# A change to a kernel

A Trainium2 kernel in raw Bass. Each change is traced through the code before it is run; then its result is given, and at the end why.

## The inputs

The reference program's inputs, by name, type and shape:

~~~text
x: float32 [4, 256, 128]
ctx_768: float32 [4, 256, 96]
L0_xattn_wq1: float32 [128, 1024]
L0_xattn_wk1: float32 [128, 1024]
L0_xattn_wv1: float32 [128, 1024]
L0_xattn_wo1: float32 [1024, 128]
L0_xattn_bo1: float32 [128]
L0_xattn_g1: float32 [128]
L0_xattn_b1: float32 [128]
L0_xattn_wq2: float32 [128, 1024]
L0_xattn_wk2: float32 [96, 1024]
L0_xattn_wv2: float32 [96, 1024]
L0_xattn_wo2: float32 [1024, 128]
L0_xattn_bo2: float32 [128]
L0_xattn_g2: float32 [128]
L0_xattn_b2: float32 [128]
L0_xattn_w_ff1: float32 [128, 1024]
L0_xattn_b_ff1: float32 [1024]
L0_xattn_w_ff2: float32 [512, 128]
L0_xattn_b_ff2: float32 [128]
L0_xattn_g3: float32 [128]
L0_xattn_b3: float32 [128]
L1_xattn_Wq1: float32 [128, 1024]
L1_xattn_Wk1: float32 [128, 1024]
L1_xattn_Wv1: float32 [128, 1024]
L1_xattn_Wo1: float32 [1024, 128]
L1_xattn_bo1: float32 [128]
L1_xattn_Wq2: float32 [128, 1024]
L1_xattn_Wk2: float32 [96, 1024]
L1_xattn_Wv2: float32 [96, 1024]
L1_xattn_Wo2: float32 [1024, 128]
L1_xattn_bo2: float32 [128]
L1_xattn_Wp: float32 [128, 1024]
L1_xattn_bp: float32 [1024]
L1_xattn_W2: float32 [512, 128]
L1_xattn_b2: float32 [128]
L1_xattn_g1: float32 [128]
L1_xattn_be1: float32 [128]
L1_xattn_g2: float32 [128]
L1_xattn_be2: float32 [128]
L1_xattn_g3: float32 [128]
L1_xattn_be3: float32 [128]
~~~

## The kernel

This version passes the check below. Parts that the changes do not touch are left out, as marked.

~~~python
from contextlib import ExitStack
import concourse.bass as bass
from concourse import mybir
F32 = mybir.dt.float32
F32R = mybir.dt.float32r
I32 = mybir.dt.int32
ACT = mybir.ActivationFunctionType
ALU = mybir.AluOpType
AX = mybir.AxisListType
P = 128
EPS = 1e-5
RSQRT_MAGIC = 1597463007.0
NEWTON_STEPS = 3
LN_LINKS = 4 + 3 * NEWTON_STEPS + 1
def transformer_kernel(nc, x, ctx, wq, wk_self, wv_self, wk_cross, wv_cross, wo, w_up, w_down,
                       columns, rows, out):
    batches, seq, width = x.shape
# ... lines 18 to 20 left out
    head_dim = 64
    pairs = inner // P
    tokens = batches * seq
    tiles = tokens // P
    halves = 2
    half = tokens // halves
    tiles_half = tiles // halves
    seq_tiles = seq // P
    units = batches * 2
    hidden = w_down.shape[1]
    hidden_tiles = hidden // P
    scale = float(head_dim) ** -0.5
    v_chunks = tiles * inner // 512
    n_cols = columns.shape[1] // layers
    G = {"self": 0, "cross": 2, "mlp": 4}
    B_UP = 6
    ROW = {"self": 0, "cross": 1, "mlp": 2}
    ATT = {"self": 0, "cross": 1}
    LN = {"self": 0, "cross": 1, "mlp": 2}
    assert width == P and seq == 256 and tokens == 1024 and units == 8 and pairs == 8
    with ExitStack() as stack:
        def sb(name, shape, dt=F32):
            return stack.enter_context(nc.sbuf_tensor(name, shape, dt))
        def sem(name):
            return stack.enter_context(nc.semaphore(name))
# ... lines 46 to 58 left out
        h_full = sb("h_full", [P, tokens])
        h_hi = sb("h_hi", [P, tokens], F32R)
        h_lo = sb("h_lo", [P, tokens], F32R)
        ctx_rows = sb("ctx_rows", [P, tiles, ctx_width])
        ctx_hi = sb("ctx_hi", [P, tokens], F32R)
        ctx_lo = sb("ctx_lo", [P, tokens], F32R)
# ... lines 65 to 67 left out
        wo_sb = sb("wo_sb", [P, pairs, width])
        w_down_sb = sb("w_down_sb", [P, hidden_tiles, width])
        wv_hi = sb("wv_hi", [P, inner], F32R)
        wv_lo = sb("wv_lo", [P, inner], F32R)
        wp_hi = sb("wp_hi", [P, 2, P], F32R)
        wp_lo = sb("wp_lo", [P, 2, P], F32R)
# ... lines 74 to 81 stand in the diff
        probs = sb("probs", [P, 4, seq_tiles, seq])
        row_sum = sb("row_sum", [P, 4, seq_tiles])
        inv_sum = sb("inv_sum", [P, 4, seq_tiles])
# ... lines 85 to 91 stand in the diff
        turn_bank = [bank("turn0"), bank("turn1")]
        pv_bank = [bank("pv0"), bank("pv1")]
        proj_bank = [bank("proj0"), bank("proj1")]
        up_bank = turn_bank + proj_bank
        x_loaded, ctx_loaded, cols_loaded, rows_loaded = (
            sem("x_loaded"), sem("ctx_loaded"), sem("cols_loaded"), sem("rows_loaded"))
        wv_loaded, wqk_loaded, wo_loaded = sem("wv_loaded"), sem("wqk_loaded"), sem("wo_loaded")
        w_up_loaded, w_down_loaded = sem("w_up_loaded"), sem("w_down_loaded")
        out_stored = sem("out_stored")
        v_pair_copied = [sem("v_pair_copied0"), sem("v_pair_copied1")]
        zeroed, ident_ready = sem("zeroed"), sem("ident_ready")
        ctx_turned, ctx_hi_ready, ctx_ready = sem("ctx_turned"), sem("ctx_hi_ready"), sem("ctx_ready")
        wv_split, pair_split, w_up_split = sem("wv_split"), sem("pair_split"), sem("w_up_split")
        v_made, qk_made = sem("v_made"), sem("qk_made")
        wo_used, w_down_used = sem("wo_used"), sem("w_down_used")
        pool_link = sem("pool_link")
        row_added = sem("row_added")
        ln_link, ln_turned, h_full_ready, h_ready = (
# ... lines 110 to 118 stand in the diff
            sem("up_made"), sem("gate_made"), sem("gate_done"), sem("up_out"))
        hidden_done_pool, hidden_done_dve = sem("hidden_done_pool"), sem("hidden_done_dve")
        def att_n(L, kind):
            return L * 2 + ATT[kind]
        def pair_n(L, kind, i):
            return L * (2 * pairs) + (ATT[kind] * pairs + i)
# ... lines 125 to 130 stand in the diff
            return turned_out_dve, n * len(by_dve) + (by_dve.index(u) + 1)
        v_by_dve = tuple(j for j in range(v_chunks // 2, v_chunks) if j % 2)
        v_by_act = tuple(j for j in range(v_chunks) if j not in v_by_dve)
        def v_out_by(n, j):
            if j in v_by_dve:
                return v_out_dve, n * len(v_by_dve) + (v_by_dve.index(j) + 1)
            return v_out_act, n * len(v_by_act) + (v_by_act.index(j) + 1)
# ... lines 138 to 144 left out
        def half_cols(c):
            return slice(c * half, (c + 1) * half)
        def half_tiles(c):
            return range(c * tiles_half, (c + 1) * tiles_half)
        pool_held, pe_held, act_held, dve_held, sp_held = (
            sem("pool_held"), sem("pe_held"), sem("act_held"), sem("dve_held"), sem("sp_held"))
        def v_chunk(j):
            c, part, t = j // (2 * tiles_half), j // tiles_half % 2, j % tiles_half
            return c * tiles_half + t, slice(part * 512, (part + 1) * 512)
        def v_part(j):
            t, at = v_chunk(j)
            return v_sb[:, t, at]
        block = stack.enter_context(nc.Block())
        @block.sync
        def _(sp):
            sp.dma_start(x_sb[:], x.rearrange("b (t p) d -> p (b t) d", p=P)).then_inc(x_loaded, 16)
            def load_attention(L, kind):
# ... lines 162 to 164 left out
                sp.wait_ge(wv_split, n * 2 + 1)
                sp.dma_start(wv_raw[0:k_rows, :], wv[bass.ds(L, 1)].rearrange("a p n -> (a p) n")
                             ).then_inc(wv_loaded, 16)
                sp.wait_ge(pair_split, n * pairs + 1)
                sp.dma_start(wq_raw[:], wq[bass.ds(n, 1)].rearrange("a p n -> (a p) n")
                             ).then_inc(wqk_loaded, 16)
                sp.dma_start(wk_raw[0:k_rows, :], wk[bass.ds(L, 1)].rearrange("a p n -> (a p) n")
                             ).then_inc(wqk_loaded, 16)
# ... lines 173 to 195 stand in the diff
                sp.dma_start(w_up_raw[:], w_up[bass.ds(L, 1)].rearrange("a p n -> (a p) n")
                             ).then_inc(w_up_loaded, 16)
# ... lines 198 to 206 stand in the diff
        @block.gpsimd
        def _(pool):
            pool.dma_start(rows_all[:], rows.rearrange("a n -> (a n)").partition_broadcast(P)
                           ).then_inc(rows_loaded, 16)
            pool.memset(ident[:], 0.0).then_inc(zeroed, 1)
# ... lines 212 to 216 left out
            def split(hi, lo, raw, link, done):
                pool.tensor_copy(hi, raw).then_inc(pool_link, 1)
                pool.wait_ge(pool_link, link)
                return pool.tensor_tensor(lo, raw, hi.bitcast(F32), ALU.subtract).then_inc(done, 1)
            links_att = 2 + 2 * pairs
            links_layer = 2 * links_att + 1
            def split_pair(L, kind, i):
                k_rows = P if kind == "self" else ctx_width
                link = L * links_layer + (ATT[kind] * links_att + 2) + i * 2
                pool.wait_ge(qk_made, pair_n(L, kind, i) * 4 + 1)
                pool.sem_inc(pool_held, 1)
                at = bass.ds(i * P, P)
                pool.tensor_copy(wp_hi[:, 0, :], wq_raw[:, at]).then_inc(pool_link, 1)
                pool.tensor_copy(wp_hi[0:k_rows, 1, :], wk_raw[0:k_rows, at]).then_inc(pool_link, 1)
                pool.wait_ge(pool_link, link + 2)
                pool.sem_inc(pool_held, 1)
                pool.tensor_tensor(wp_lo[:, 0, :], wq_raw[:, at], wp_hi[:, 0, :].bitcast(F32), ALU.subtract)
                pool.tensor_tensor(wp_lo[0:k_rows, 1, :], wk_raw[0:k_rows, at],
                                   wp_hi[0:k_rows, 1, :].bitcast(F32), ALU.subtract).then_inc(pair_split, 1)
            def add_row(L, kind, c):
                pool.wait_ge(ln_link, ln_n(L, kind, c) * LN_LINKS + LN_LINKS)
                pool.sem_inc(pool_held, 1)
                row = rows_all[:, bass.ds(L * (3 * width) + ROW[kind] * width, width)]
# ... lines 240 to 245 stand in the diff
                pool.wait_ge(wv_loaded, (n + 1) * 16)
                pool.wait_ge(v_made, n * v_chunks + 1)
                pool.sem_inc(pool_held, 1)
                for part in range(2):
                    at = slice(part * 512, (part + 1) * 512)
                    split(wv_hi[0:k_rows, at], wv_lo[0:k_rows, at], wv_raw[0:k_rows, at],
                          L * links_layer + (ATT[kind] * links_att + part + 1), wv_split)
                pool.wait_ge(wqk_loaded, (n + 1) * 32)
# ... lines 254 to 261 stand in the diff
                attention(L, "cross")
                pool.wait_ge(w_up_loaded, (L + 1) * 16)
                pool.wait_ge(w_down_used, L * halves + 1)
                pool.sem_inc(pool_held, 1)
                split(w_up_hi[:], w_up_lo[:], w_up_raw[:], (L + 1) * links_layer, w_up_split)
                for c in range(halves):
                    add_row(L, "mlp", c)
                    for f in range(gated_by_pool):
                        j = c * hidden_tiles + f
                        pool.wait_ge(up_out, L * (halves * gated_by_pool) + (c * gated_by_pool + f + 1))
                        pool.tensor_tensor(hidden_t[:, f, half_cols(c)], hidden_t[:, f, half_cols(c)],
                                           gate[:, j % 4, :], ALU.mult).then_inc(hidden_done_pool, 1)
        @block.tensor
        def _(pe):
            def product(out_ap, st, mv):
                nc.tensor.matmul(out_ap, st[1], mv[0], start=True, stop=False)
                nc.tensor.matmul(out_ap, st[0], mv[1], start=False, stop=False)
                return nc.tensor.matmul(out_ap, st[0], mv[0], start=False, stop=True)
            def turn_norm(L, kind, c):
                pe.wait_ge(ln_link, ln_n(L, kind, c) * LN_LINKS + LN_LINKS)
                for j, t in enumerate(half_tiles(c)):
                    last = nc.tensor.transpose(pv_bank[c][:, j * P:(j + 1) * P], xn[:, t, :], ident[:])
                last.then_inc(ln_turned, 1)
            def project_v(L, kind, chunks):
                k_rows, s_hi, s_lo = (P, h_hi, h_lo) if kind == "self" else (ctx_width, ctx_hi, ctx_lo)
                n = att_n(L, kind)
                for j in chunks:
                    t, to = v_chunk(j)
                    if j == 0 or j == tiles_half:
                        pe.wait_ge(wv_split, n * 2 + (2 + j // tiles_half))
                    if j >= 2:
                        pe.wait_ge(*v_out_by(n, j - 2))
                    at = slice(t * P, (t + 1) * P)
                    product(turn_bank[j % 2][:],
                            (s_hi[0:k_rows, at], s_lo[0:k_rows, at]),
                            (wv_hi[0:k_rows, to], wv_lo[0:k_rows, to])).then_inc(v_made, 1)
            def project_qk(kind, which, c, to_bank):
                k_rows, s_hi, s_lo = (P, h_hi, h_lo) if which == 0 or kind == "self" else (ctx_width, ctx_hi, ctx_lo)
                at = half_cols(c)
# ... lines 301 to 324 stand in the diff
                    pe.wait_ge(*turned_out_by(n - 1, units - 2))
                for kt in range(seq_tiles):
                    for s in range(seq_tiles):
                        m = nc.tensor.transpose(
                            turn_bank[u % 2][:, kt * seq + s * P:kt * seq + (s + 1) * P],
                            probs[:, u % 4, s, kt * P:(kt + 1) * P], ident[:])
                m.then_inc(turned, 1)
            def weigh(n, b):
                if b % 2 == 0:
# ... lines 334 to 340 stand in the diff
                        head = slice(hh * head_dim, (hh + 1) * head_dim)
                        m = nc.tensor.matmul(pv_bank[b % 2][head, 0:seq],
                                             v_pair[:, b * seq_tiles + kt, head],
                                             probs_t[:, (2 * b + hh) % 4, kt, :],
                                             start=(kt == 0), stop=(kt == seq_tiles - 1))
# ... lines 346 to 392 stand in the diff
            def last_units(L, kind, then):
                n = pair_n(L, kind, pairs - 1)
                turn(n, 5)
                project_out(L, kind, 0, (0, 1))
                turn(n, 6)
                weigh(n, 2)
                turn(n, 7)
                project_out(L, kind, 0, (2, 3))
                weigh(n, 3)
                project_out(L, kind, 1, (4, 5))
                project_out(L, kind, 1, (6,))
                turn_norm(L, then, 0)
                project_out(L, kind, 1, (7,))
# ... lines 406 to 411 stand in the diff
                    j = t % tiles_half
                    for i in range(pairs):
                        m = nc.tensor.matmul(score_bank[c][:, j * P:(j + 1) * P],
                                             heads_t[:, i, t * P:(t + 1) * P], wo_sb[:, i, :],
                                             start=(i == 0), stop=(i == pairs - 1))
                if some_tiles[-1] % tiles_half == tiles_half - 1:
                    m.then_inc(wo_used, 1)
            def attention(L, kind):
                n = att_n(L, kind)
                if kind == "self":
                    pe.wait_ge(h_ready, ln_n(L, kind, 0) + 1)
                project_v(L, kind, range(0, v_chunks // 2 - 2))
                pe.wait_ge(pair_split, n * pairs + 2)
                pe.wait_ge(h_ready, ln_n(L, kind, 0) + 1)
                project_qk(kind, 0, 0, 0)
                project_qk(kind, 1, 0, 1)
                project_v(L, kind, range(v_chunks // 2 - 2, v_chunks // 2))
                turn_norm(L, kind, 1)
                pair_body(L, kind, 0, False, True)
                pe.sem_inc(pe_held, 1)
                with pe.Fori(1, pairs - 1) as i:
                    pair_body(L, kind, i, True, True)
                pair_body(L, kind, pairs - 1, True, False)
                last_units(L, kind, "cross" if kind == "self" else "mlp")
            def project_up(L, c):
                n = L * (halves * hidden_tiles)
                pe.wait_ge(h_ready, ln_n(L, "mlp", c) + 1)
                for f in range(hidden_tiles):
                    j = c * hidden_tiles + f
                    for which, to in ((1, score_bank[j % 2]), (0, up_bank[j % 4])):
                        if which == 1 and c == 0 and f < 2:
                            pe.wait_ge(residual_done, L * (3 * halves) + halves + f + 1)
                        elif which == 1:
# ... lines 445 to 450 left out
                        at = slice(which * hidden + f * P, which * hidden + (f + 1) * P)
                        product(to[:], (w_up_hi[:, at], w_up_lo[:, at]),
                                (h_hi[:, half_cols(c)], h_lo[:, half_cols(c)])
                                ).then_inc((up_made, gate_made)[which], 1)
# ... lines 455 to 466 left out
            def mlp(L):
# ... lines 468 to 471 left out
                project_down(L, 0, half_tiles(0))
# ... lines 473 to 477 left out
            for credit in (v_made, qk_made, wo_used, w_down_used, pv_made):
                nc.tensor.transpose(pv_bank[0][:, 0:P], ident[:], ident[:]).then_inc(credit, 1)
            pe.wait_ge(ctx_loaded, 16)
            for c in range(halves):
                for j, t in enumerate(half_tiles(c)):
# ... lines 483 to 487 left out
            with pe.Fori(0, layers) as L:
                attention(L, "self")
                attention(L, "cross")
                mlp(L)
        @block.scalar
        def _(act):
            def load_table(func):
                nc.scalar.activation(table_scratch[:], cols[:, 0:1], func)
            def norm_full(L, kind, c):
                act.wait_ge(ln_turned, ln_n(L, kind, c) + 1)
                act.sem_inc(act_held, 1)
                for h in (h_hi, h_full):
                    m = nc.scalar.activation(h[:, half_cols(c)], pv_bank[c][:], ACT.Identity,
                                             bias=cols[:, bass.ds(L * n_cols + (G[kind] + 1), 1)],
                                             scale=cols[:, bass.ds(L * n_cols + G[kind], 1)])
                m.then_inc(h_full_ready, 1)
            def v_out(L, kind, chunks):
                n = att_n(L, kind)
                for j in chunks:
                    if j not in v_by_act:
                        continue
                    act.wait_ge(v_made, n * v_chunks + j + 2)
# ... lines 510 to 516 stand in the diff
                for s in range(seq_tiles):
                    m = nc.scalar.activation(probs[:, u % 4, s, :], score_bank[u % 2][:, s * seq:(s + 1) * seq],
                                             ACT.Exp, bias=neg_max[:, u % 4, s:s + 1],
                                             accum_out=row_sum[:, u % 4, s:s + 1])
                m.then_inc(exped, 1)
            def turned_out(n, u):
                act.wait_ge(turned, n * units + (u + 1))
                nc.scalar.activation(probs_t[:, u % 4, :, :].rearrange("p a b -> p (a b)"),
                                     turn_bank[u % 2][:], ACT.Copy).then_inc(turned_out_act, 1)
            def heads_t_out(n, i, b):
                act.wait_ge(pv_made, n * batches + (b + 2))
                act.sem_inc(act_held, 1)
                nc.scalar.activation(heads_t[:, bass.ds(i, 1), b * seq:(b + 1) * seq].rearrange("p a b -> p (a b)"),
# ... lines 530 to 566 stand in the diff
            def attention(L, kind):
                n = pair_n(L, kind, 0)
                norm_full(L, kind, 0)
                v_out(L, kind, range(0, v_chunks // 2 - 2))
                qk_high(n, 0, 0, 0, 0)
                qk_high(n, 1, 1, 0, 1)
                v_out(L, kind, range(v_chunks // 2 - 2, v_chunks // 2))
                norm_full(L, kind, 1)
                pair_body(L, kind, 0, False, True)
                with act.Fori(1, pairs - 1) as i:
                    pair_body(L, kind, i, True, True)
                pair_body(L, kind, pairs - 1, True, False)
                last = pair_n(L, kind, pairs - 1)
                turned_out(last, 6)
                heads_t_out(last, pairs - 1, 2)
                turned_out(last, 7)
                heads_t_out(last, pairs - 1, 3)
            act.dma_start(ctx_rows[:], ctx.rearrange("b (t p) d -> p (b t) d", p=P)).then_inc(ctx_loaded, 16)
            act.dma_start(cols[:], columns).then_inc(cols_loaded, 16)
            for c in range(halves):
                act.wait_ge(ctx_turned, c + 1)
                nc.scalar.activation(ctx_hi[0:ctx_width, half_cols(c)], turn_bank[c][0:ctx_width, :],
                                     ACT.Copy).then_inc(ctx_hi_ready, 1)
            act.wait_ge(cols_loaded, 16)
            with act.Fori(0, layers) as L:
                attention(L, "self")
                attention(L, "cross")
# ... lines 594 to 596 left out
                for j in range(halves * hidden_tiles):
# ... lines 598 to 603 left out
                    act.sem_inc(act_held, 1)
                    nc.scalar.activation(gate[:, j % 4, :], score_bank[j % 2][:], ACT.Gelu,
                                         bias=cols[:, bass.ds(L * n_cols + (B_UP + hidden_tiles + f), 1)]
                                         ).then_inc(gate_done, 1)
                    if f < gated_by_pool:
                        act.wait_ge(up_made, n + j + 1)
                        act.sem_inc(act_held, 1)
                        nc.scalar.activation(hidden_t[:, f, half_cols(c)], up_bank[j % 4][:], ACT.Identity,
                                             bias=cols[:, bass.ds(L * n_cols + (B_UP + f), 1)]
# ... lines 613 to 615 left out
        def _(dve):
            def norm_moments(L, kind, c):
                base = ln_n(L, kind, c) * LN_LINKS
                ts = half_tiles(c)
                h = slice(ts[0], ts[-1] + 1)
# ... lines 621 to 624 left out
                dve.sem_inc(dve_held, 1)
# ... lines 626 to 628 left out
            def norm_rstd(L, kind, c):
                base = ln_n(L, kind, c) * LN_LINKS
                ts = half_tiles(c)
                h = slice(ts[0], ts[-1] + 1)
                dve.wait_ge(ln_link, base + 2)
                nc.vector.tensor_scalar(half_var[:, h], mean_var[:, h, 1], -0.5, -0.5 * EPS, ALU.mult, ALU.add)
                nc.vector.tensor_scalar(var_eps[:, h], mean_var[:, h, 1], EPS, None, ALU.add).then_inc(ln_link, 1)
                dve.wait_ge(ln_link, base + 3)
                nc.vector.tensor_scalar(rstd[:, h].bitcast(I32), var_eps[:, h].bitcast(I32), -0.5, RSQRT_MAGIC,
                                        ALU.mult, ALU.add).then_inc(ln_link, 1)
                for k in range(NEWTON_STEPS):
                    dve.wait_ge(ln_link, base + 4 + 3 * k)
                    nc.vector.tensor_tensor(newton[:, h], rstd[:, h], rstd[:, h], ALU.mult).then_inc(ln_link, 1)
                    dve.wait_ge(ln_link, base + 5 + 3 * k)
                    nc.vector.tensor_tensor(newton[:, h], newton[:, h], half_var[:, h], ALU.mult).then_inc(ln_link, 1)
                    dve.wait_ge(ln_link, base + 6 + 3 * k)
                    nc.vector.scalar_tensor_tensor(out=rstd[:, h], in0=newton[:, h], scalar=1.5, in1=rstd[:, h],
                                                   op0=ALU.add, op1=ALU.mult).then_inc(ln_link, 1)
            def norm_scaled(L, kind, c):
                ts = half_tiles(c)
                dve.wait_ge(ln_link, ln_n(L, kind, c) * LN_LINKS + LN_LINKS - 1)
                for t in ts:
                    m = nc.vector.tensor_scalar(xn[:, t, :], x_sb[:, t, :], mean_var[:, t, 0:1], rstd[:, t:t + 1],
                                                ALU.subtract, ALU.mult)
# ... lines 653 to 657 left out
            def norm_low(L, kind, c):
                n = ln_n(L, kind, c)
                at = half_cols(c)
                dve.wait_ge(h_full_ready, n + 1)
                nc.vector.tensor_tensor(h_lo[:, at], h_full[:, at], h_hi[:, at].bitcast(F32),
                                        ALU.subtract).then_inc(h_ready, 1)
            def residual(L, stage, c, from_bank):
                n = L * (3 * halves) + LN[stage] * halves + c
                dve.wait_ge(row_added, n + 1)
                at = half_tiles(c)
                rows_c = x_sb[:, at[0]:at[-1] + 1, :].rearrange("p t d -> p (t d)")
                nc.vector.tensor_tensor(rows_c, from_bank[:], rows_c, ALU.add).then_inc(residual_done, 1)
                return n + 1
            def v_out(L, kind, chunks):
                n = att_n(L, kind)
                for j in chunks:
                    if j not in v_by_dve:
                        continue
                    dve.wait_ge(v_made, n * v_chunks + j + 2)
# ... lines 677 to 685 stand in the diff
                nc.vector.tensor_reduce(neg_max[:, u % 4, :],
                                        score_bank[u % 2][:].rearrange("p (s k) -> p s k", k=seq),
                                        AX.X, ALU.max, negate=True).then_inc(maxed, 1)
            def turned_out(n, u):
                dve.wait_ge(turned, n * units + (u + 1))
                nc.vector.tensor_copy(probs_t[:, u % 4, :, :].rearrange("p a b -> p (a b)"),
                                      turn_bank[u % 2][:]).then_inc(turned_out_dve, 1)
# ... lines 693 to 735 stand in the diff
            def attention(L, kind):
                n = pair_n(L, kind, 0)
                norm_low(L, kind, 0)
                if kind == "self":
                    norm_rows(L, kind, 1)
                else:
                    sum_then_norm(L, "self", "cross", 1)
                qk_low(n, 0, 0, 0, 0)
                qk_low(n, 1, 1, 0, 1)
                pair_body(L, kind, 0, False, True)
                with dve.Fori(1, pairs - 1) as i:
                    pair_body(L, kind, i, True, True)
                pair_body(L, kind, pairs - 1, True, False)
                last = pair_n(L, kind, pairs - 1)
                normalise(last, 7)
                turned_out(last, 5)
            def sum_then_norm(L, stage, then, c):
                dve.wait_ge(wo_used, att_n(L, stage) * halves + c + 2)
                done = residual(L, stage, c, score_bank[c])
                dve.wait_ge(residual_done, done)
                norm_rows(L, then, c)
            def gated(L, j):
# ... lines 758 to 761 left out
                nc.vector.scalar_tensor_tensor(out=hidden_t[:, f, half_cols(c)], in0=up_bank[j % 4][:],
                                               scalar=cols[:, bass.ds(L * n_cols + (B_UP + f), 1)],
                                               in1=gate[:, j % 4, :],
                                               op0=ALU.add, op1=ALU.mult).then_inc(hidden_done_dve, 1)
# ... lines 766 to 768 left out
            for c in range(halves):
                at = half_cols(c)
                dve.wait_ge(ctx_hi_ready, c + 1)
                nc.vector.tensor_tensor(ctx_lo[0:ctx_width, at], turn_bank[c][0:ctx_width, :],
                                        ctx_hi[0:ctx_width, at].bitcast(F32), ALU.subtract).then_inc(ctx_ready, 1)
            with dve.Fori(0, layers) as L:
                attention(L, "self")
                sum_then_norm(L, "self", "cross", 0)
                attention(L, "cross")
                sum_then_norm(L, "cross", "mlp", 0)
                norm_low(L, "mlp", 0)
                sum_then_norm(L, "cross", "mlp", 1)
# ... lines 781 to 784 left out
                done = residual(L, "mlp", 0, pv_bank[0])
                dve.wait_ge(residual_done, done)
# ... lines 787 to 792 left out
                done = residual(L, "mlp", 1, pv_bank[1])
                dve.wait_ge(residual_done, done)
# ... lines 795 to 802 left out
def kernel(**inputs):
# ... lines 804 to 835 left out
    out = nc.dram_tensor("out_0_dram", tuple(inputs["x"].shape), _mybir.dt.float32, kind="ExternalOutput").ap()
# ... lines 837 to 839 left out
~~~

## The check

Each version is built for the chip and then run in the instruction-level simulator with its race detector on. The run must end, and the outputs must be finite and agree with the reference within bounds. A version can fail by a data race, a semaphore race, a deadlock, NaN or inf, wrong values, a read of memory that it has not written, or a refusal by the build. The simulator fills memory that was never written with NaN and refuses most reads of bytes that still belong to an earlier tile. The race detector takes semaphore waits and drains, with what follows from them, as order. Queue order serves between TensorE's matmuls and transposes, except in the row-tile case below; on another engine it does not order a compute instruction's write after an earlier compute instruction's read, whatever the distance. It also counts as data races, when nothing orders them, two engines on one PSUM bank and 32-partition quadrant, reads included; two matmuls from different row tiles of one tiling mode into one bank and quadrant; and two Pool instructions in which different Q7 cores both read or both write the same 16 partitions, the cores being counted from each operand's start partition. A wait on an engine's compute instruction covers its earlier compute instructions. Most reads of SBUF or PSUM bytes last written under another tensor's name are refused, padding included.

## Change 1, to the kernel above

~~~diff
--- before.py
+++ after.py
@@ -74,8 +74,10 @@
         w_up_raw = sb("w_up_raw", [P, 2 * hidden])
         w_up_hi = sb("w_up_hi", [P, 2 * hidden], F32R)
         w_up_lo = sb("w_up_lo", [P, 2 * hidden], F32R)
-        qk_hi = [sb("q_hi", [P, tokens], F32R), sb("k_hi", [P, tokens], F32R)]
-        qk_lo = [sb("q_lo", [P, tokens], F32R), sb("k_lo", [P, tokens], F32R)]
+        q_hi = sb("q_hi", [P, half], F32R)
+        k_hi = sb("k_hi", [P, tokens], F32R)
+        qk_lo = [sb("q_lo", [P, half], F32R), sb("k_lo", [P, half], F32R)]
+        mixed = [sb("q_mixed", [P, 2, tokens], F32R), sb("k_mixed", [P, 2, tokens], F32R)]
         v_sb = sb("v_sb", [P, tiles, inner])
         v_pair = sb("v_pair", [P, tiles, P])
         neg_max = sb("neg_max", [P, 4, seq_tiles])
@@ -85,7 +87,7 @@
         probs_t = sb("probs_t", [P, 4, seq_tiles, seq])
         heads_t = sb("heads_t", [P, pairs, tokens])
         hidden_t = heads_t
-        gate = sb("gate", [P, 4, half])
+        gate = probs_t[:].rearrange("p u k q -> p u (k q)")
         credits = sb("credits", [P, 3])
         table_scratch = sb("table_scratch", [P, 1])
         score_bank = [bank("score0"), bank("score1")]
@@ -110,9 +112,12 @@
             sem("ln_link"), sem("ln_turned"), sem("h_full_ready"), sem("h_ready"))
         v_out_act, v_out_dve = sem("v_out_act"), sem("v_out_dve")
         qk_hi_out, qk_lo_out = sem("qk_hi_out"), sem("qk_lo_out")
+        mixed_copied = [[[sem(f"{w}_{part}_copied{hh}") for hh in range(2)] for part in ("high", "low")]
+                        for w in ("q", "k")]
         scored, maxed, exped, turned = sem("scored"), sem("maxed"), sem("exped"), sem("turned")
         turned_out_dve, turned_out_act = sem("turned_out_dve"), sem("turned_out_act")
-        pv_made, inverted, normed = sem("pv_made"), sem("inverted"), sem("normed")
+        pv_made, inverted = sem("pv_made"), sem("inverted")
+        normed_pool, normed_dve = sem("normed_pool"), sem("normed_dve")
         heads_out_done = sem("heads_out_done")
         attended, residual_done = sem("attended"), sem("residual_done")
         up_made, gate_made, gate_done, up_out = (
@@ -125,6 +130,16 @@
         def ln_n(L, kind, c):
             return L * (3 * halves) + (LN[kind] * halves + c)
         by_act, by_dve = (0, 2, 4, 6, 7), (1, 3, 5)
+        norm_by_pool = (1, 3, 5)
+        norm_by_dve = tuple(u for u in range(units) if u not in norm_by_pool)
+        def normed_by(n, u):
+            if u in norm_by_pool:
+                return normed_pool, n * len(norm_by_pool) + (norm_by_pool.index(u) + 1)
+            return normed_dve, n * len(norm_by_dve) + (norm_by_dve.index(u) + 1)
+        def parts_at(which, part, c):
+            if part:
+                return qk_lo[which][:]
+            return k_hi[:, half_cols(c)] if which else q_hi[:]
         def turned_out_by(n, u):
             if u in by_act:
                 return turned_out_act, n * len(by_act) + (by_act.index(u) + 1)
@@ -173,23 +188,46 @@
                 sp.wait_ge(wo_used, n * halves + 1)
                 sp.dma_start(wo_sb[:], wo[bass.ds(n, 1)].rearrange("a (i p) n -> p (a i) n", p=P)
                              ).then_inc(wo_loaded, 16)
-            def copy_values(L, kind):
+            def copy_values(L, kind, i, c, weighed):
+                sp.wait_ge(pv_made, weighed)
+                at = half_tiles(c)
+                at = slice(at[0], at[-1] + 1)
+                sp.dma_start(v_pair[:, at, :], v_sb[:, at, bass.ds(i * P, P)]).then_inc(v_pair_copied[c], 16)
+            def copy_parts(n, c, scores_done=None):
+                for which in range(2):
+                    for part, out_of_psum in ((0, qk_hi_out), (1, qk_lo_out)):
+                        sp.wait_ge(out_of_psum, n * 4 + (2 * c + which + 1))
+                        if scores_done is not None:
+                            sp.sem_inc(sp_held, 1)
+                            sp.wait_ge(scored, scores_done)
+                            scores_done = None
+                        for hh in range(2):
+                            row = (which + part + hh) % 2
+                            to = mixed[which][row * head_dim:(row + 1) * head_dim, hh, half_cols(c)]
+                            sp.dma_start(to.bitcast(F32),
+                                         parts_at(which, part, c)[hh * head_dim:(hh + 1) * head_dim, :].bitcast(F32)
+                                         ).then_inc(mixed_copied[which][part][hh], 16)
+            def copy_pair(L, kind, i, has_next):
+                n = pair_n(L, kind, i)
+                copy_values(L, kind, i, 0, n * batches + 1 - batches // 2)
+                copy_parts(n, 1, n * units)
+                copy_values(L, kind, i, 1, n * batches + 1)
+                if has_next:
+                    copy_parts(n + 1, 0, n * units + units // 2)
+            def copy_attention(L, kind):
                 n = att_n(L, kind)
-                def copy_half(i, c, weighed):
-                    sp.wait_ge(pv_made, weighed)
-                    at = half_tiles(c)
-                    at = slice(at[0], at[-1] + 1)
-                    sp.dma_start(v_pair[:, at, :], v_sb[:, at, bass.ds(i * P, P)]).then_inc(v_pair_copied[c], 16)
                 first = pair_n(L, kind, 0) * batches + 1
+                copy_parts(pair_n(L, kind, 0), 0)
                 sp.wait_ge(*v_out_by(n, v_chunks // 2 - 1))
-                copy_half(0, 0, first)
+                copy_values(L, kind, 0, 0, first)
+                copy_parts(pair_n(L, kind, 0), 1)
                 sp.wait_ge(*v_out_by(n, v_chunks - 2))
                 sp.wait_ge(*v_out_by(n, v_chunks - 1))
-                copy_half(0, 1, first)
-                with sp.Fori(1, pairs) as i:
-                    done = pair_n(L, kind, i) * batches + 1
-                    copy_half(i, 0, done - batches // 2)
-                    copy_half(i, 1, done)
+                copy_values(L, kind, 0, 1, first)
+                copy_parts(pair_n(L, kind, 0) + 1, 0, pair_n(L, kind, 0) * units + units // 2)
+                with sp.Fori(1, pairs - 1) as i:
+                    copy_pair(L, kind, i, True)
+                copy_pair(L, kind, pairs - 1, False)
             with sp.Fori(0, layers) as L:
                 load_attention(L, "self")
                 sp.wait_ge(w_up_split, L + 1)
@@ -198,9 +236,9 @@
                 sp.wait_ge(w_down_used, L * halves + 1)
                 sp.dma_start(w_down_sb[:], w_down[bass.ds(L, 1)].rearrange("a (f p) n -> p (a f) n", p=P)
                              ).then_inc(w_down_loaded, 16)
-                copy_values(L, "self")
+                copy_attention(L, "self")
                 load_attention(L, "cross")
-                copy_values(L, "cross")
+                copy_attention(L, "cross")
             sp.wait_ge(residual_done, layers * 3 * halves)
             sp.dma_start(out.rearrange("b (t p) d -> p (b t) d", p=P), x_sb[:]).then_inc(out_stored, 16)
             sp.wait_ge(out_stored, 16)
@@ -240,6 +278,12 @@
                 for t in half_tiles(c):
                     last = pool.tensor_tensor(x_sb[:, t, :], x_sb[:, t, :], row, ALU.add)
                 last.then_inc(row_added, 1)
+            def normalise(n):
+                for u in norm_by_pool:
+                    pool.wait_ge(inverted, n * units + (u + 1))
+                    pool.tensor_tensor(probs[:, u % 4], probs[:, u % 4],
+                                       inv_sum[:, u % 4, :, None].broadcast_to([P, seq_tiles, seq]),
+                                       ALU.mult).then_inc(normed_pool, 1)
             def attention(L, kind):
                 k_rows = P if kind == "self" else ctx_width
                 n = att_n(L, kind)
@@ -254,8 +298,10 @@
                 split_pair(L, kind, 0)
                 for c in range(halves):
                     add_row(L, kind, c)
-                with pool.Fori(1, pairs) as i:
-                    split_pair(L, kind, i)
+                with pool.Fori(0, pairs - 1) as i:
+                    split_pair(L, kind, i + 1)
+                    normalise(pair_n(L, kind, i))
+                normalise(pair_n(L, kind, pairs - 1))
             pool.wait_ge(rows_loaded, 16)
             with pool.Fori(0, layers) as L:
                 attention(L, "self")
@@ -301,24 +347,25 @@
                 product(proj_bank[to_bank][:],
                         (wp_hi[0:k_rows, which, :], wp_lo[0:k_rows, which, :]),
                         (s_hi[0:k_rows, at], s_lo[0:k_rows, at])).then_inc(qk_made, 1)
+            def parts_copied(n, c):
+                for of_which in mixed_copied:
+                    for of_part in of_which:
+                        for copied in of_part:
+                            pe.wait_ge(copied, (n * 2 + (c + 1)) * 16)
             def score(n, u, has_prev):
                 b, hh = u // 2, u % 2
-                if u == 0:
-                    pe.wait_ge(qk_lo_out, n * 4 + 2)
-                if u == units // 2:
-                    pe.wait_ge(qk_lo_out, n * 4 + 4)
                 if u >= 2 or has_prev:
                     pe.wait_ge(exped, n * units + (u - 1))
                 head = slice(hh * head_dim, (hh + 1) * head_dim)
                 keys = slice(b * seq, (b + 1) * seq)
                 for s in range(seq_tiles):
                     qs = slice(b * seq + s * P, b * seq + (s + 1) * P)
-                    m = product(score_bank[u % 2][:, s * seq:(s + 1) * seq],
-                                (qk_hi[0][head, qs], qk_lo[0][head, qs]),
-                                (qk_hi[1][head, keys], qk_lo[1][head, keys]))
+                    to = score_bank[u % 2][:, s * seq:(s + 1) * seq]
+                    nc.tensor.matmul(to, mixed[0][:, hh, qs], mixed[1][:, hh, keys], start=True, stop=False)
+                    m = nc.tensor.matmul(to, mixed[0][head, hh, qs], k_hi[head, keys], start=False, stop=True)
                 m.then_inc(scored, 1)
             def turn(n, u, has_prev=True):
-                pe.wait_ge(normed, n * units + (u + 1))
+                pe.wait_ge(*normed_by(n, u))
                 if u >= 2:
                     pe.wait_ge(*turned_out_by(n, u - 2))
                 elif u == 0 and has_prev:
@@ -334,7 +381,8 @@
                     pe.wait_ge(v_pair_copied[b // 2], (n + 1) * 16)
                 if b >= 2:
                     pe.wait_ge(heads_out_done, n * batches + (b - 1))
-                pe.wait_ge(*turned_out_by(n, 2 * b))
+                if not (2 * b in by_act and 2 * b + 1 in by_act):
+                    pe.wait_ge(*turned_out_by(n, 2 * b))
                 pe.wait_ge(*turned_out_by(n, 2 * b + 1))
                 for kt in range(seq_tiles):
                     for hh in range(2):
@@ -346,47 +394,47 @@
                 m.then_inc(pv_made, 1)
             def pair_body(L, kind, i, has_prev, has_next):
                 n = pair_n(L, kind, i)
-                score(n, 0, has_prev)
+                parts_copied(n, 0)
                 if has_prev:
                     project_qk(kind, 0, 1, 0)
+                    score(n, 0, has_prev)
                     turn(n - 1, 5)
+                    project_qk(kind, 1, 1, 1)
+                    score(n, 1, has_prev)
+                    turn(n - 1, 6)
+                    score(n, 2, has_prev)
+                    turn(n - 1, 7)
+                    weigh(n - 1, 2)
+                    score(n, 3, has_prev)
+                    turn(n, 0)
+                    weigh(n - 1, 3)
                 else:
-                    if kind == "self":
-                        pe.wait_ge(h_ready, ln_n(L, kind, 1) + 1)
-                    project_v(L, kind, range(v_chunks // 2, v_chunks // 2 + 4))
+                    score(n, 0, has_prev)
                     pe.wait_ge(h_ready, ln_n(L, kind, 1) + 1)
                     project_qk(kind, 0, 1, 0)
-                score(n, 1, has_prev)
-                project_qk(kind, 1, 1, 1)
-                if has_prev:
-                    turn(n - 1, 6)
-                else:
+                    project_qk(kind, 1, 1, 1)
+                    project_v(L, kind, range(v_chunks // 2, v_chunks // 2 + 4))
+                    score(n, 1, has_prev)
                     project_v(L, kind, range(v_chunks // 2 + 4, v_chunks - 2))
-                score(n, 2, has_prev)
-                if has_prev:
-                    turn(n - 1, 7)
-                    weigh(n - 1, 2)
-                else:
+                    score(n, 2, has_prev)
                     project_v(L, kind, range(v_chunks - 2, v_chunks))
-                score(n, 3, has_prev)
-                if not has_prev:
+                    score(n, 3, has_prev)
                     pe.wait_ge(*v_out_by(att_n(L, kind), v_chunks - 2))
                     pe.wait_ge(*v_out_by(att_n(L, kind), v_chunks - 1))
-                turn(n, 0, has_prev)
-                if has_prev:
-                    weigh(n - 1, 3)
-                score(n, 4, has_prev)
+                    turn(n, 0, has_prev)
+                parts_copied(n, 1)
                 if has_next:
                     pe.wait_ge(pair_split, n + 3)
                     project_qk(kind, 0, 0, 0)
+                score(n, 4, has_prev)
+                if has_next:
+                    project_qk(kind, 1, 0, 1)
                 turn(n, 1)
                 score(n, 5, has_prev)
-                if has_next:
-                    project_qk(kind, 1, 0, 1)
                 turn(n, 2)
+                weigh(n, 0)
                 score(n, 6, has_prev)
                 turn(n, 3)
-                weigh(n, 0)
                 score(n, 7, has_prev)
                 turn(n, 4)
                 weigh(n, 1)
@@ -406,6 +454,7 @@
             def project_out(L, kind, c, some_tiles):
                 if some_tiles[0] % tiles_half == 0:
                     pe.wait_ge(wo_loaded, (att_n(L, kind) + 1) * 16)
+                    pe.wait_ge(exped, pair_n(L, kind, pairs - 1) * units + (units - 1 + c))
                 done = some_tiles[-1] // seq_tiles + 1
                 pe.wait_ge(heads_out_done, (pair_n(L, kind, pairs - 1)) * batches + done)
                 for t in some_tiles:
@@ -510,7 +559,7 @@
                     nc.scalar.activation(v_part(j), turn_bank[j % 2][:], ACT.Copy).then_inc(v_out_act, 1)
             def qk_high(n, j, which, c, from_bank):
                 act.wait_ge(qk_made, n * 4 + j + 2)
-                nc.scalar.activation(qk_hi[which][:, half_cols(c)], proj_bank[from_bank][:], ACT.Copy,
+                nc.scalar.activation(parts_at(which, 0, c), proj_bank[from_bank][:], ACT.Copy,
                                      scale=(scale, 1.0)[which]).then_inc(qk_hi_out, 1)
             def exponentials(n, u):
                 act.wait_ge(maxed, n * units + u + 1)
@@ -530,37 +579,38 @@
                                      pv_bank[b % 2][:, 0:seq], ACT.Copy).then_inc(heads_out_done, 1)
             def pair_body(L, kind, i, has_prev, has_next):
                 n = pair_n(L, kind, i)
-                exponentials(n, 0)
                 if has_prev:
                     qk_high(n, 2, 0, 1, 0)
+                    exponentials(n, 0)
+                    qk_high(n, 3, 1, 1, 1)
                     turned_out(n - 1, 6)
+                    exponentials(n, 1)
+                    turned_out(n - 1, 7)
+                    exponentials(n, 2)
+                    heads_t_out(n - 1, i - 1, 2)
+                    turned_out(n, 0)
+                    exponentials(n, 3)
+                    heads_t_out(n - 1, i - 1, 3)
                 else:
+                    exponentials(n, 0)
+                    qk_high(n, 2, 0, 1, 0)
+                    qk_high(n, 3, 1, 1, 1)
                     v_out(L, kind, range(v_chunks // 2, v_chunks // 2 + 4))
-                    qk_high(n, 2, 0, 1, 0)
-                exponentials(n, 1)
-                qk_high(n, 3, 1, 1, 1)
-                if has_prev:
-                    turned_out(n - 1, 7)
-                else:
+                    exponentials(n, 1)
                     v_out(L, kind, range(v_chunks // 2 + 4, v_chunks - 2))
-                exponentials(n, 2)
-                if has_prev:
-                    heads_t_out(n - 1, i - 1, 2)
-                else:
+                    exponentials(n, 2)
                     v_out(L, kind, range(v_chunks - 2, v_chunks))
-                turned_out(n, 0)
-                exponentials(n, 3)
-                if has_prev:
-                    heads_t_out(n - 1, i - 1, 3)
+                    turned_out(n, 0)
+                    exponentials(n, 3)
+                if has_next:
+                    qk_high(n, 4, 0, 0, 0)
                 exponentials(n, 4)
                 if has_next:
-                    qk_high(n, 4, 0, 0, 0)
+                    qk_high(n, 5, 1, 0, 1)
                 turned_out(n, 2)
                 exponentials(n, 5)
-                if has_next:
-                    qk_high(n, 5, 1, 0, 1)
+                heads_t_out(n, i, 0)
                 exponentials(n, 6)
-                heads_t_out(n, i, 0)
                 turned_out(n, 4)
                 exponentials(n, 7)
                 heads_t_out(n, i, 1)
@@ -677,9 +727,9 @@
                     nc.vector.tensor_copy(v_part(j), turn_bank[j % 2][:]).then_inc(v_out_dve, 1)
             def qk_low(n, j, which, c, from_bank):
                 dve.wait_ge(qk_hi_out, n * 4 + j + 1)
-                nc.vector.scalar_tensor_tensor(out=qk_lo[which][:, half_cols(c)], in0=proj_bank[from_bank][:],
+                nc.vector.scalar_tensor_tensor(out=parts_at(which, 1, c), in0=proj_bank[from_bank][:],
                                                scalar=(scale, 1.0)[which],
-                                               in1=qk_hi[which][:, half_cols(c)].bitcast(F32),
+                                               in1=parts_at(which, 0, c).bitcast(F32),
                                                op0=ALU.mult, op1=ALU.subtract).then_inc(qk_lo_out, 1)
             def maxima(n, u):
                 dve.wait_ge(scored, n * units + u + 1)
@@ -693,43 +743,48 @@
             def normalise(n, u):
                 dve.wait_ge(exped, n * units + (u + 1))
                 nc.vector.reciprocal(inv_sum[:, u % 4, :], row_sum[:, u % 4, :]).then_inc(inverted, 1)
+                if u in norm_by_pool:
+                    return
                 dve.wait_ge(inverted, n * units + (u + 1))
                 for s in range(seq_tiles):
                     m = nc.vector.tensor_scalar(probs[:, u % 4, s, :], probs[:, u % 4, s, :],
                                                 inv_sum[:, u % 4, s:s + 1], None, ALU.mult)
-                m.then_inc(normed, 1)
+                m.then_inc(normed_dve, 1)
             def pair_body(L, kind, i, has_prev, has_next):
                 n = pair_n(L, kind, i)
-                maxima(n, 0)
                 if has_prev:
+                    qk_low(n, 2, 0, 1, 0)
+                    maxima(n, 0)
                     normalise(n - 1, 7)
                     turned_out(n - 1, 5)
+                    qk_low(n, 3, 1, 1, 1)
                 else:
+                    maxima(n, 0)
                     norm_low(L, kind, 1)
+                    qk_low(n, 2, 0, 1, 0)
+                    qk_low(n, 3, 1, 1, 1)
                     v_out(L, kind, range(v_chunks // 2, v_chunks // 2 + 4))
                 maxima(n, 1)
                 normalise(n, 0)
-                qk_low(n, 2, 0, 1, 0)
                 if not has_prev:
                     v_out(L, kind, range(v_chunks // 2 + 4, v_chunks - 2))
                 maxima(n, 2)
                 normalise(n, 1)
-                qk_low(n, 3, 1, 1, 1)
                 if not has_prev:
                     v_out(L, kind, range(v_chunks - 2, v_chunks))
                 maxima(n, 3)
                 normalise(n, 2)
+                if has_next:
+                    qk_low(n, 4, 0, 0, 0)
                 maxima(n, 4)
                 normalise(n, 3)
+                if has_next:
+                    qk_low(n, 5, 1, 0, 1)
                 turned_out(n, 1)
                 maxima(n, 5)
-                if has_next:
-                    qk_low(n, 4, 0, 0, 0)
                 normalise(n, 4)
                 maxima(n, 6)
                 turned_out(n, 3)
-                if has_next:
-                    qk_low(n, 5, 1, 0, 1)
                 normalise(n, 5)
                 maxima(n, 7)
                 normalise(n, 6)
~~~

### Trace

**1. The hunks, in order.**
- Buffers: `q_hi` [P, 512], `k_hi` [P, 1024], `qk_lo` two [P, 512], `mixed` two [P, 2, 1024]; `gate` becomes a view of `probs_t`.
- Semaphores: eight `mixed_copied`; `normed` splits into `normed_pool` and `normed_dve`.
- Helpers: `normed_by`, `parts_at`.
- SP: `copy_parts`, `copy_pair` and `copy_attention` move q and k parts into `mixed`.
- Pool: `normalise` for u = 1, 3, 5; loop now 0..6 with a tail.
- PE: `parts_copied`, a two-matmul `score`, a shorter wait in `weigh`, a reordered `pair_body`, an `exped` wait in `project_out`.
- ACT and DVE: reordered to match.

**2. Space.** Old q/k parts plus gate take 4·4096 + 8192 = 24576 bytes per partition. New ones take 2048 + 4096 + 2·2048 + 2·8192 = 26624. Growth is 2 KiB. Some allocations are left out, so the total cannot be formed. Nine more semaphores join 57, of the 256 on the core, of which some are reserved.

**3. Is the product the same?** `row = (which + part + hh) % 2`. For hh = 0, q high lands in rows 0-63 and q low in 64-127; k low lands in rows 0-63 and k high in 64-127. The K=128 matmul gives q_hi·k_lo + q_lo·k_hi. For hh = 1 the halves swap on both sides. The second matmul uses `mixed[0][head, hh, qs]`, which is q high in `head`, with `k_hi[head, keys]`. All three old terms are present. Source and destination are [64, 512], both seen as F32, so the HWDGE copy has no cast.

**4. Row tiles.** The K=64 matmul starts at partition 0 for even u and 64 for odd u. The bank is `u % 2`, so the two 64-row tiles never share a bank. The companion K=128 matmul is of another tiling mode. The named collision concerns different row tiles of one mode, and PE queue order covers the rest.

**5. Overwriting `q_hi`, `qk_lo` and `proj_bank`.** `qk_high(n, 2, ...)` overwrites `q_hi` from c = 0. Its `qk_made` wait needs `project_qk(kind, 0, 1, 0)`, behind `parts_copied(n, 0)`: eight waits at (2n+1)·16. The low copies themselves followed `qk_lo_out`, so DVE has finished reading `q_hi` and the projection bank. Jobs 4 and 5 stand behind `parts_copied(n, 1)`. Each copy semaphore has one DMA in flight, so a full multiple of 16 means that DMA landed, as the Trainium skill's DMA page requires.

**6. Overwriting `k_hi`.** Job 5 writes half 0 after `project_qk(kind, 1, 0, 1)`, issued after `score(n, 0..3)`. Job 3 writes half 1 after `score(n-1, 7)`. The TensorE page states that MATMULs complete in program order. The first read of `k_hi` is ordered by ACT, `qk_hi_out`, SP, DMA, then `parts_copied`.

**7. Overwriting `mixed`.** For pair n, c = 1, SP waits `scored >= 8n`: the last reader is `score(n-1, 7)`. For n+1, c = 0 it waits 8n+4, so scores 0..3 are done. The first pair has no such wait, but `qk_hi_out >= 4n+1` needs a projection issued after every score of the preceding attention.

**8. Pool normalisation.** Pool waits `inverted >= 8n+u+1`. DVE waited `exped` before the reciprocal, so `probs` and `inv_sum` are written. The operands are SBUF, [P, 2, 256]. Slot 1 of `inv_sum` is rewritten at u = 5 after `exped` 5; ACT issued that after `turned_out(n, 2)`, hence after turn 1 had waited `normed_pool`. Slot 3 at u = 7 follows `turned_out(n, 4)`, hence turn 3. Slot 1 in the next pair follows `turned_out(n, 6)`. Counts are 3n+1..3 for Pool and 5n+1..5 for DVE, and `turn` looks up the same tuples. All Pool instructions here start at partition 0, so cores keep their own partitions.

**9. Reuse of `probs`.** Exp 4 follows turned_out 0; exps 5 and 6 follow turned_out 2; exp 7 follows turned_out 4. In the next pair, exp 0 needs turn 4 (already waited), exp 1 follows turned_out 6, exp 2 needs turn 6, exp 3 follows turned_out 7. Closed.

**10. PSUM banks.** `weigh` drops only the wait on 6, and 7 is later on the same ACT semaphore. `weigh(n, 0)` needs `heads_t_out(n-1, ..., 2)`, which ACT issues before `turned_out(n, 0)`; that wait stays. `weigh(n, 1)` waits turned_out 2, after heads 3. Turn 1 reuses bank 1 after `weigh(n-1, 3)` waited turned_out 7. `project_out` waits `exped` 8n+7 for bank 0 and 8n+8 for bank 1.

**11. Is there a cycle in a middle pair?** Pool holds `split_pair(i+1)` before `normalise(i)`. The split needs pair i's c = 1 projections; those need `turn(n-1, 5)`, whose Pool work precedes. PE then takes `pair_split` n+3 before turn 1, which needs Pool u = 1 after the split. DVE runs qk_low 2, maxima 0, normalise 7, turned_out 5, qk_low 3, maxima 1; PE runs project, score 0, turn 5, project, score 1, turn 6. ACT's qk_high 3 needs the second projection, which on PE stands behind turn 5, and on ACT it follows exp 0. Later DVE's qk_low 5 needs ACT exp 4, whose maxima 4 is earlier on DVE. No ring forms.

**12. Is SP in a ring?** In pair 1 it waits `pv_made` 4n-1 (weighs 0 and 1 of pair n-1), copies c = 1, waits 4n+1 (weighs 2 and 3), then copies the next c = 0. `weigh(n-1, 3)` needs nothing behind that wait. The last `copy_pair` omits the next pair, and PE projects none.

**13. First pair.** PE does score 0, both projections, V 8-11, score 1, V 12-13, score 2, V 14-15, score 3. DVE's norm_low 1 follows maxima 0, then qk_low 2 and 3, V 9 and 11. ACT does exp 0, qk_high 2 and 3, V 8 and 10. These agree. The wait on `h_ready` precedes both half-1 projections and V. `turn(n, 0, False)` keeps both `v_out` waits.

**14. `gate` over `probs_t`.** Both are [P, 4, 512] under one tensor. MLP matmuls follow all weighs on PE. The gate waits before GELU and the waits in `project_down` are in left-out lines; next-attention writes follow `turned`, behind the MLP on PE. No printed line breaks this.

**15. Weighing.** No fault is found. The riskiest new access is the DMA refill of `mixed` under running scores, closed by `sp.wait_ge(scored, scores_done)`. Residual risk lies in whether the builder accepts F32R matmul operands filled through a bitcast DMA, on which the Trainium skill does not say, and in the mixed K=128/K=64 accumulation. The forecast is a pass.

Verdict before the run: it passes the check (chance of passing: 80 in 100).

### Result

The version passed the check.

## Why change 1 passed

A near version failed with a data race:

~~~text
PsumBankConflict: PSUM bank conflict (core 0): PE WRITE(score0) and the earlier Activation READ(score0) both use PSUM bank 0, partitions 0-31, and nothing orders them: the earlier instruction is Activation instruction #244 and engine PE is only synchronized with Activation instructions through #242.
Prior Instruction I-3137 : ACT Activation out=[dt.float32@probs_set+1280:[[2048, 128], [1, 256]], dt.float32@row_sum_set+5:[[8, 128], [1, 1]]] in=[dt.float32@score0_set+256:[[512, 128], [1, 256]], dt.float32@neg_max_set+5:[[8, 128], [1, 1]], 1, 0] func=ActivationFunctionType.Exp  update:S[exped]++1
[cut]
~~~

From that version to this one:

~~~diff
--- before.py
+++ after.py
@@ -455,4 +455,5 @@
                 if some_tiles[0] % tiles_half == 0:
                     pe.wait_ge(wo_loaded, (att_n(L, kind) + 1) * 16)
+                    pe.wait_ge(exped, pair_n(L, kind, pairs - 1) * units + (units - 1 + c))
                 done = some_tiles[-1] // seq_tiles + 1
                 pe.wait_ge(heads_out_done, (pair_n(L, kind, pairs - 1)) * batches + done)
~~~

The change moves `heads_t_out(n, i, 0)` on ACT ahead of `exponentials(n, 6)`. `project_out(L, kind, 0, (0, 1))` overwrites `score_bank[0]` and, the added wait apart, waits of ACT's work only for the first `heads_out_done` of the last pair. In the passing kernel before the change, that increment came after exp 6, the last ACT read of bank 0, so the one wait covered both. Now it comes before. Nothing else PE waits on reaches exp 6: `score(n, 7)` waits `exped` 8n+6, which is exp 5, and turn 5 needs only exp 5 and work of DVE and Pool that waits for no later exponential.

The added wait, `units - 1 + c`, gives 8n+7 for bank 0 (exp 6 done) and 8n+8 for bank 1 (exp 7 done). DVE's maximum is covered too, since the exponential waits `maxed`.

The near version lacks exactly this line. Its message names an `Exp` reading `score0_set+256` and writing `probs_set+1280`: slot 2, s = 1, in bank 0, which is unit 6. PE is synchronized through #242 while the read is #244. The rule, that two engines on one PSUM bank and quadrant must be ordered, reads included, comes from the check, the message and the Trainium skill's PSUM page, where it is a hardware error on the chip.

The trace in hindsight. The forecast was right. Step 10 decided it, reading the `exped` waits correctly as 8n+7 and 8n+8, but without noticing that the move of `heads_t_out(n, i, 0)` made the first one necessary. Step 15 put the riskiest access at the refill of `mixed`; the run of the near version exposes bank 0 instead. Step 14 rested on left-out lines for `gate` over `probs_t`. The result settles, for build and simulator, the doubts about operands filled through a bitcast DMA and about the K=128 and K=64 matmuls in one accumulation; on a chip both are not run.

To carry over. When a change moves an instruction whose semaphore increment also stood for earlier reads on its engine, recount what each waiter still covers, in particular the last read of a PSUM bank that the waiter then overwrites.
